# A change to a kernel

A Trainium2 kernel in raw Bass for eight cores. Each change is traced through the code before it is run; then its result is given, and at the end why.

## The inputs

The reference program's inputs, by name, type and shape, before any split over the cores:

~~~text
L0_attn_x: float32 [4, 1024, 128]
L0_attn_ln_w: float32 [128]
L0_attn_ln_b: float32 [128]
L0_attn_W_in: float32 [128, 512]
L0_attn_conv_w: float32 [256, 1, 4]
L0_attn_conv_b: float32 [256]
L0_attn_W_xproj: float32 [256, 136]
L0_attn_W_dt: float32 [8, 256]
L0_attn_b_dt: float32 [256]
L0_attn_A_log: float32 [256, 64]
L0_attn_D: float32 [256]
L0_attn_W_out: float32 [256, 128]
L0_ffn_wqkv: float32 [2, 128, 1536]
L0_ffn_q_scale: float32 [2, 64]
L0_ffn_k_scale: float32 [2, 64]
L0_ffn_wo: float32 [2, 512, 128]
L0_ffn_ln_g: float32 [2, 128]
L0_ffn_ln_b: float32 [2, 128]
L0_ffn_w1: float32 [2, 128, 682]
L0_ffn_b1: float32 [2, 682]
L0_ffn_w2: float32 [2, 341, 128]
L0_ffn_b2: float32 [2, 128]
L0_c: float32 [4, 128]
L0_wmod: float32 [128, 768]
~~~

## The kernel

This version passes the check below. Parts that the changes do not touch are left out, as marked.

~~~python
from contextlib import ExitStack
import numpy as np
import concourse.bass as bass
from concourse import mybir
F32 = mybir.dt.float32
BF16 = mybir.dt.bfloat16
ALU = mybir.AluOpType
ACT = mybir.ActivationFunctionType
AX = mybir.AxisListType.X
P = 128
BATCHES = 4
CORES = 8
PARTS = CORES // BATCHES
L = 1024
BANK = 512
NC2 = L // BANK
D = 128
HALVES = 2
DI = HALVES * P
NS = 64
TAPS = 4
RANK = D // 16
GRP = 32
NG = 2 * NS // GRP
LAYERS = 2
HEADS = 8
DH = 64
WIN = 64
# ... lines 29 to 32 left out
FROWS = [min(P, HID - P * f) for f in range(FB)]
OWN = 9 * WIN
REACH = LAYERS * (WIN + 2)
HALO = 4
LIVE = OWN + HALO
WARM = L - LIVE
OFF = L - OWN
LW = LIVE // NC2
KEPT = L - OWN
assert OWN - REACH + HALO >= KEPT and LIVE % NC2 == 0
AW = OWN + WIN
CW = AW // NC2
A0 = L - AW
# ... lines 46 to 51 left out
CCOLS = [(WIN - HALO, CW), (CW, AW)]
FCOLS = [(WIN, CW), (CW, AW)]
TILES = BANK // P
T_BLOCKS = 4
T_PAIRS = T_BLOCKS // 2
TURNED = T_BLOCKS * P
UPRIGHT = LIVE - TURNED
# ... lines 59 to 71 left out
SILU = "silu_and_others"
# ... lines 73 to 76 left out
class Steps:
    def __init__(self, eng, sem):
        self.eng, self.sem, self.k = eng, sem, 0
    def done(self, inst):
        inst.then_inc(self.sem, 1)
        self.k += 1
        return self.k
    def wait(self, k=None):
        self.eng.wait_ge(self.sem, self.k if k is None else k)
# ... lines 86 to 97 left out
WO_BANKS = (5, 4)
W2_BANKS = (3, 5)
# ... lines 100 to 103 left out
def adaln_block(nc, x, vecs, W_in, conv_w, W_xproj, W_dt, A_log, W_out, wqkv, wo, w1, w2, wmod,
# ... lines 105 to 107 left out
    with ExitStack() as ctx:
        def sb(name, shape, dt=F32):
            return ctx.enter_context(nc.sbuf_tensor(name, shape, dt))
        def sem(name):
            return ctx.enter_context(nc.semaphore(name))
        ps = ctx.enter_context(nc.psum_tensor("ps", [P, 8, BANK], F32))
        def banks(first, n=NC2, rows=slice(0, P)):
            return ps[rows, first:first + n, :].rearrange("p a b -> p (a b)")
        ident = sb("ident", [P, P])
        ident16 = sb("ident16", [P, P], BF16)
        centre = sb("centre", [P, P])
        mean_col = sb("mean_col", [P, 1])
        ln_var = sb("ln_var", [P, NC2, CWIN])
        rstd = sb("rstd", [P, NC2, CWIN])
        minus_half = sb("minus_half", [P, 1])
        xT = sb("xT", [P, L])
        hres = sb("hres", [P, L])
        hf = sb("hf", [P, AW])
        lnA = sb("lnA", [P, L])
# ... lines 127 to 132 stand in the diff
        vec_s = sb("vec_s", [P, sum(VECS.values())])
        at, col = {}, 0
        for name, width in VECS.items():
            at[name], col = vec_s[:, col:col + width], col + width
        qv = at["qk"].rearrange("p (l a) -> p l a", a=4)
        b1s = at["b1"].rearrange("p (l a f) -> p l a f", a=2, f=FB)
        epsv = sb("epsv", [P, 5])
        heads = sb("heads", [P, 2, GRP])
        unhead = sb("unhead", [P, P])
        mask = sb("mask", [P, 2, BANK], BF16)
        ARENA = 35700
        arena = sb("arena", [P, ARENA])
# ... lines 145 to 152 left out
        zs = carve3(HALVES, LIVE)
        zt = carve3(T_BLOCKS, DI)
        gated_t = carve3(T_BLOCKS, DI)
# ... lines 156 to 209 left out
        hs = carve(AW)
        fs = carve(AW)
        gbuf = carve3(FB, CW)
        abuf = carve3(FB, CW)
        qbd = carve(PAIRS * (NWIN + 1) * P).rearrange("p (a w n) -> p a w n", a=PAIRS, w=NWIN + 1)
        kT = carve3(PAIRS, AW)
        vtok = carve3(NWIN, INNER)
        oT = carve3(PAIRS, OWN)
        qcos = carve3(2, CW)
        qsin = carve3(2, CW)
        qsq = carve3(SQUARES, CW)
        ex, pT, pr = (carve3(2, BANK) for _ in range(3))
        nlog = carve(CW)
        ninv = carve(CW)
        nrest = carve(CW)
        nmax = carve3(2, PAIRS)
        qinv = carve3(NWIN + 1, PAIRS)
        ssum = carve3(2, PAIRS)
# ... lines 228 to 241 stand in the diff
        b_in = [sem(f"b_in{k}") for k in range(ROWS_B)]
        mod_loads = [(wmod_s, wmod), (ident[:], k_ident)]
        x_in = [s["x0_in"], s["x1_in"]]
        mamba_loads = [(w_in, W_in),
                       (convw, conv_w[0:P].rearrange("d o k -> o (d k)").broadcast_to([P, P * TAPS])),
                       (conv_cols, conv_w[P:DI].rearrange("d o k -> d (o k)")),
                       (A, A_log.rearrange("(m p) n -> p m n", p=P)),
# ... lines 249 to 261 left out
        def table(act, name):
            act.sem_inc(s["marks"], 1)
            act.preload_act_table_set(name)
        block = ctx.enter_context(nc.Block())
        @block.sync
        def _(sp):
            for ch in range(NC2):
                sp.dma_start(xT[:, ch * BANK:(ch + 1) * BANK], x[:, ch * BANK:(ch + 1) * BANK]).then_inc(x_in[ch], 16)
            for dst, src in mod_loads:
                sp.dma_start(dst, src).then_inc(s["mod_in"], 16)
            for dst, src in mamba_loads:
                sp.dma_start(dst, src).then_inc(s["mamba_in"], 16)
            for dst, src in layer_loads(0):
                sp.dma_start(dst, src).then_inc(weights_in[0], 16)
            sp.dma_start(heads[:], k_heads).then_inc(s["consts_in"], 16)
            def b_load(G):
                sp.dma_start(B_row[G % ROWS_B], b_rows[G:G + 1].broadcast_to([P, L])).then_inc(b_in[G % ROWS_B], 16)
            sp.wait_ge(s["bc_ok"], NC2)
            sp.dma_start(b_rows, bc[0:NS]).then_inc(s["b_out"], 16)
            sp.dma_start(c_rows, bc[NS:2 * NS, WARM:T0]).then_inc(s["c_out"], 16)
# ... lines 282 to 285 left out
            sp.dma_start(C_up, c_rows.unsqueeze(0).broadcast_to([P, NS, UPRIGHT])).then_inc(s["c_in"], 16)
            for G in range(2, ROWS_B):
                b_load(G)
            for G in range(ROWS_B, NS):
                sp.wait_ge(s["dbu_ok"], G - ROWS_B + 1)
                sp.wait_ge(s["dbp_ok"], HALVES * (G - ROWS_B + 1))
                b_load(G)
            sp.wait_ge(s["batch_ok"], NC2)
            for dst, src in layer_loads(1):
                sp.dma_start(dst, src).then_inc(weights_in[1], 16)
            for l in range(LAYERS):
                sp.wait_ge(s["v_ok"], ATILES * (l + 1) + 2)
                sp.dma_start(vtok[0:WIN, 1:NWIN:2, :], vtok[WIN:P, 0:NWIN - 1:2, :]).then_inc(s["v_moved"], 16)
                sp.dma_start(vtok[WIN:P, 1:NWIN:2, :], vtok[0:WIN, 2:NWIN:2, :]).then_inc(s["v_moved"], 16)
            for ch, (c0, c1) in enumerate(FCOLS):
                sp.wait_ge(s["end_ok"], ch + 1)
                sp.dma_start(out[:, c0 - WIN:c1 - WIN], xT[:, A0 + c0:A0 + c1]).then_inc(s["stored"], 16)
            sp.wait_ge(s["stored"], 16 * NC2)
        @block.tensor
        def _(pe):
# ... lines 306 to 315 left out
            def deviations(src, waits):
                for ch in range(NC2):
                    pe.wait_ge(*waits[ch])
                    x_ch = src(ch)
                    pe.matmul(ps[:, 4 + ch, 0:x_ch.shape[1]], centre[:], x_ch, start=True, stop=True)\
                        .then_inc(s["ln_dev"], 1)
            def ln_variances(q):
                for ch in range(NC2):
                    pe.wait_ge(s["ln_sq"], NC2 * q + ch + 1)
                    variances(6 + ch, lnB, ch * BANK, LN_WIDTHS[q]).then_inc(s["ln_var_ps"], 1)
            def ln_roots(q):
                for ch in range(NC2):
                    pe.wait_ge(s["ln_rstd"], NC2 * q + ch + 1)
                    on_all_rows(6 + ch, ch, LN_WIDTHS[q]).then_inc(s["ln_bc"], 1)
            def chunk(ap, ch, width=BANK, first=0):
                return ap[:, first + ch * width:first + (ch + 1) * width]
# ... lines 332 to 359 left out
            for ch in range(NC2):
                pe.wait_ge(s["xn_ok"], ch + 1)
                pe.matmul(ps[:, 2 + ch, :], w_in[:, P:DI], chunk(xn, ch, first=TAPS - 1), start=True, stop=True)\
                    .then_inc(s["xi_ps"], 1)
# ... lines 364 to 366 left out
            for ch in range(NC2):
# ... lines 368 to 370 left out
                mm.then_inc(s["xc_ps"], 1)
            pe.wait_ge(s["conv_ok"], 1)
            for m in range(HALVES):
                for k in (1, 0):
                    pe.wait_ge(s["u_ok"], HALVES - k)
# ... lines 376 to 384 left out
            pe.wait_ge(s["ln_kept"], NC2 * 2)
            for ch in range(NC2):
                bc_rows(ch)
            pe.wait_ge(s["ln_bc"], NC2 * 2)
            pe.wait_ge(s["xn_ok"], NC2)
# ... lines 390 to 393 left out
            mm.then_inc(s["z_ps"], 1)
# ... lines 395 to 398 left out
            mm.then_inc(s["z_ps"], 1)
# ... lines 400 to 404 left out
            mm.then_inc(s["ct_ps"], 1)
# ... lines 406 to 416 left out
            mm.then_inc(s["y_acc"], 1)
            def turn_pair(G, k):
                bank = ps[:, HT_BANK if G < NS - 1 or k == 0 else 6, :]
                pe.wait_ge(s["h_ok"], HALVES * (G + 1))
                if G or k:
                    if G < NS - 1 or k == 0:
                        pe.wait_ge(s["ht_ok"], T_PAIRS * G + k)
                for b in range(2):
                    for m in range(HALVES):
                        tokens = slice(UPRIGHT + (2 * k + b) * P, UPRIGHT + (2 * k + b + 1) * P)
                        mm = pe.transpose(bank[:, b * DI + m * P:b * DI + (m + 1) * P], hst[G % STATES][:, m, tokens],
                                          ident[:])
                mm.then_inc(s["ht_ps"], 1)
            def sum_pair(G, k):
                pe.wait_ge(s["ht_ok"], T_PAIRS * G + k + 1)
                pe.matmul(ps[:, k, :], ident[:], turned_C[(T_PAIRS * G + k) % TURNS], start=False, stop=False,
                          skip_group_check=True).then_inc(s["yt_acc"], 1)
            def sum_upright(G):
                pe.wait_ge(s["hc_ok"], G + 1)
                pe.wait_ge(s["dbu_ok"], min(G + 5, NS))
                pe.matmul(ps[:, UP_BANK, 0:HALVES * UPRIGHT], ident[:], up_C[G % 2].rearrange("p a n -> p (a n)"),
                          start=False, stop=False, skip_group_check=True).then_inc(s["y_up"], 1)
            for G in range(NS):
                turn_pair(G, 0)
                if G:
                    sum_pair(G - 1, 1)
                    sum_upright(G - 1)
                turn_pair(G, 1)
# ... lines 445 to 452 stand in the diff
                    for m in range(HALVES):
                        mm = pe.transpose(ps[:, 7 - 4 * k, m * DI + b * P:m * DI + (b + 1) * P],
                                          gated_t[:, 2 * k + b, m * P:(m + 1) * P], ident[:])
                mm.then_inc(s["back_ps"], 1)
            for ch in range(NC2):
                pe.wait_ge(s["gated"], ch + 1)
                if ch == 0:
# ... lines 460 to 466 stand in the diff
            ln_roots(2)
            def project(l, st):
                ch, j = st // BLOCKS, st % BLOCKS
                c0, c1 = CCOLS[ch]
                col = (j // PAIRS) * INNER + (j % PAIRS) * P
                if j == 0:
                    pe.wait_ge(s["hs_ok"], NC2 * l + ch + 1)
                pe.wait_ge(s["halves_ok"], STEPS * l + st + 1)
                pe.matmul(ps[:, st % 2, 0:c1 - c0], w_qkv[l][:, col:col + P], hs[:, c0:c1], start=True, stop=True)
                pe.matmul(ps[:, 2 + st % 2, 0:c1 - c0], w_rot[l][:, col:col + P], hs[:, c0:c1],
                          start=True, stop=True).then_inc(s["qk_ps"], 1)
            def values(l, t):
                n = ATILES * l + t
                pe.wait_ge(s["v_ok"], n + 1)
                pe.matmul(ps[:, 6 + n % 2, :], hs[:, t * P:(t + 1) * P], w_qkv[l][:, 2 * INNER:],
                          start=True, stop=True).then_inc(s["v_ps"], 1)
            def norms(l, st):
# ... lines 484 to 492 left out
            def query_norms(l, ch):
                pe.wait_ge(s["norm_min"], NC2 * l + ch + 1)
                c0 = CCOLS[ch][0]
                for w in range(max(ch * CWIN, 1), (ch + 1) * CWIN):
                    cols = slice(w * WIN - c0, (w + 1) * WIN - c0)
# ... lines 498 to 502 left out
            def inverse(l, f):
                ch, hp = f // PAIRS, f % PAIRS
                pe.wait_ge(s["norm_min"], NC2 * l + ch + 1)
                rows = slice(hp * GRP, (hp + 1) * GRP)
# ... lines 507 to 533 left out
            def weigh(l, w):
# ... lines 535 to 539 left out
                for hp in range(PAIRS):
                    for h in range(2):
                        head = slice(hp * P + h * DH, hp * P + (h + 1) * DH)
                        mm = pe.matmul(ps[h * DH:(h + 1) * DH, 4, hp * WIN:(hp + 1) * WIN], vtok[:, w, head],
                                       pT[:, n % 2, head], start=True, stop=True, skip_group_check=True)
                mm.then_inc(s["o_ps"], 1)
            def ffn(l, what, ch, f):
                K = NC2 * l + ch
                c0, c1 = FCOLS[ch]
                width = c1 - c0
                if what == "wo":
                    pe.wait_ge(s["o_ok"], NWIN * l + c1 // WIN)
                    if K and ch == 0:
                        pe.wait_ge(s["f_in"], K)
                    for hp in range(PAIRS):
                        mm = pe.matmul(ps[:, WO_BANKS[ch], 0:width], w_o[l][:, hp, :], oT[:, hp, c0 - WIN:c1 - WIN],
                                       start=(hp == 0), stop=(hp == PAIRS - 1))
                    mm.then_inc(s["wo_ps"], 1)
                if what == "dev":
                    pe.wait_ge(s["fs_ok"], K + 1)
                    if ch:
                        pe.wait_ge(s["f_in"], K)
                    pe.matmul(ps[:, 5, 0:width], centre[:], fs[:, c0:c1], start=True, stop=True).then_inc(s["f_dev"], 1)
                if what == "var":
                    pe.wait_ge(s["f_sq"], K + 1)
                    pe.wait_ge(s["f_kept"], K + 1)
                    variances(5, fsq, 0, width).then_inc(s["f_var"], 1)
                if what == "norm":
                    pe.wait_ge(s["f_rstd"], K + 1)
                    on_all_rows(5, ch, width).then_inc(s["f_bc"], 1)
                if what == "ag":
                    rows, o = FROWS[f], f * P
# ... lines 572 to 578 stand in the diff
                        pe.wait_ge(s["ff_ok"], FB * K + before)
                    pe.matmul(ps[0:rows, a_bank, 0:width], w_1[l][:, o:o + rows], fin[:, c0:c1], start=True, stop=True)
                    pe.matmul(ps[0:rows, g_bank, 0:width], w_1[l][:, HID + o:HID + o + rows], fin[:, c0:c1],
                              start=True, stop=True).then_inc(s["ag_ps"], 1)
                if what == "w2":
                    for k, rows in enumerate(FROWS):
                        pe.wait_ge(s["ff_ok"], FB * K + k + 1)
                        mm = pe.matmul(ps[:, W2_BANKS[ch], 0:width], w_2[l][0:rows, k, :], abuf[0:rows, k, 0:width],
                                       start=(k == 0), stop=(k == FB - 1))
                    mm.then_inc(s["w2_ps"], 1)
# ... lines 589 to 591 left out
            for l in range(LAYERS):
# ... lines 593 to 628 left out
        def _(act):
            own = Steps(act, s["act_step"])
            def ln_squares(q):
                width = LN_WIDTHS[q]
                for ch in range(NC2):
                    act.wait_ge(s["ln_dev"], NC2 * q + ch + 1)
                    act.activation(lnB[:, ch * BANK:ch * BANK + width], ps[:, 4 + ch, 0:width],
                                   ACT.Square).then_inc(s["ln_sq"], 1)
            def ln_eps(q):
                tiles = len(blocks_of(LN_WIDTHS[q]))
                for ch in range(NC2):
                    act.wait_ge(s["ln_var_ps"], NC2 * q + ch + 1)
                    act.activation(ln_var[:, ch, 0:tiles], ps[:, 6 + ch, 0:tiles], ACT.Identity, bias=epsv[:, 0:1]).then_inc(s["ln_eps"], 1)
# ... lines 642 to 644 left out
            act.activation(silu_c[:], at["c"], ACT.Silu).then_inc(s["silu_c"], 1)
# ... lines 646 to 650 left out
            act.copy(w_xT, ps[0:RANK, 0, 0:DI]).then_inc(s["wxt_ok"], 1)
            act.wait_ge(s["wstep_ps"], 1)
            act.copy(w_step.rearrange("p a n -> p (a n)"), ps[:, 1, 0:HALVES * DI]).then_inc(s["wstep_ok"], 1)
            for m, src, ready in ((1, u[:, 1, :], (s["conv_ok"], 1)), (0, banks(0), (s["xc_ps"], NC2))):
                act.wait_ge(*ready)
                act.activation(u[:, m, :], src, ACT.Silu, bias=at["conv_b"][:, m:m + 1]).then_inc(s["u_ok"], 1)
            act.wait_ge(s["mamba_in"], 16 * len(mamba_loads))
            table(act, EXP)
            own.done(act.activation(A, A, ACT.Exp))
            own.wait()
            act.mul(A, A, -1.0).then_inc(s["a_ok"], 1)
            for m in range(HALVES):
                act.wait_ge(s["dt_ps"], m + 1)
                act.activation(spY[:, m, :], banks(2 - 2 * m), ACT.Abs, bias=at["b_dt"][:, m:m + 1])\
                    .then_inc(s["sp_abs"], 1)
                act.wait_ge(s["sp_abs"], m + 1)
                act.activation(spY[:, m, :], spY[:, m, :], ACT.Exp, scale=-1.0).then_inc(s["sp_y"], 1)
                act.wait_ge(s["sp_y"], m + 1)
                act.activation(spT[:, m, :], spY[:, m, :], ACT.Identity, scale=-0.25, bias=epsv[:, 4:5])\
                    .then_inc(s["sp_t"], 1)
                act.activation(banks(2 - 2 * m), banks(2 - 2 * m), ACT.Relu, bias=at["b_dt"][:, m:m + 1])\
                    .then_inc(s["sp_relu"], 1)
            act.wait_ge(s["sp_y"], HALVES)
# ... lines 674 to 684 stand in the diff
                if G:
                    act.wait_ge(s["h_ok"], HALVES * (G - 1) + m + 1)
                act.activation(decay(m), steps[:, m, :], ACT.Exp, scale=A[:, m, G:G + 1]).then_inc(s["da_ok"], 1)
            def turned_outputs(G, k):
                n = T_PAIRS * G + k
                bank = ps[:, HT_BANK if G < NS - 1 or k == 0 else 6, :]
                act.wait_ge(s["ht_ps"], n + 1)
                if n >= TURNS:
                    act.wait_ge(s["yt_acc"], n - TURNS + 1)
# ... lines 694 to 696 left out
                o.then_inc(s["ht_ok"], 1)
            act.wait_ge(s["sp_ok"], HALVES)
            act.wait_ge(s["zs_ok"], 2)
            act.wait_ge(s["ct_ok"], 1)
            table(act, EXP)
            act.wait_ge(s["a_ok"], 1)
            for m in range(HALVES):
                act.wait_ge(s["tail_ok"], m + 1)
                decays(0, m)
            decays(1, 0)
            for G in range(1, NS):
                decays(G, 1)
                turned_outputs(G - 1, 0)
# ... lines 710 to 719 stand in the diff
            act.copy(zs[:, :, UPRIGHT:UPRIGHT + 2 * P], ps[:, 7, :].rearrange("p (a n) -> p a n", a=HALVES))\
                .then_inc(s["gated"], 1)
            ln_squares(2)
            ln_eps(2)
            def squares(l, st):
                n = STEPS * l + st
                act.wait_ge(s["qk_ps"], n + 1)
# ... lines 727 to 730 left out
            def value_copy(l, t):
                n = ATILES * l + t
                act.wait_ge(s["v_ps"], n + 1)
                act.copy(vtok[:, 2 * t, :], ps[:, 6 + n % 2, :]).then_inc(s["v_ok"], 1)
# ... lines 735 to 746 left out
            def exps(l, w):
# ... lines 748 to 750 left out
                for hp in range(PAIRS):
                    cols = slice(hp * P, (hp + 1) * P)
# ... lines 753 to 755 left out
            def turned(l, w):
# ... lines 757 to 759 left out
                act.copy(pT[:, n % 2, :], ps[:, 2 + n % 2, :]).then_inc(s["pt_ok"], 1)
            def ffn(l, what, ch, f):
                K = NC2 * l + ch
                width = FCOLS[ch][1] - FCOLS[ch][0]
                if what == "dev":
                    act.wait_ge(s["f_dev"], K + 1)
                    act.activation(fsq[:, 0:width], ps[:, 5, 0:width], ACT.Square).then_inc(s["f_sq"], 1)
                if what == "var":
                    act.wait_ge(s["f_var"], K + 1)
                    tiles = len(blocks_of(width))
                    act.activation(ln_var[:, ch, 0:tiles], ps[:, 5, 0:tiles], ACT.Identity, bias=epsv[:, 0:1]).then_inc(s["f_eps"], 1)
                if what == "ag":
                    rows = FROWS[f]
                    act.wait_ge(s["ag_ps"], FB * K + f + 1)
                    if f == 0 and K:
                        act.wait_ge(s["ff_ok"], FB * K)
                    act.activation(gbuf[0:rows, f, 0:width], ps[0:rows, row_banks(ch, f, l == LAYERS - 1)[1], 0:width],
                                   ACT.Gelu, bias=b1s[0:rows, l, 1, f:f + 1]).then_inc(s["g_ok"], 1)
# ... lines 778 to 821 left out
        def _(dve):
            own = Steps(dve, s["vec_step"])
            def ln_cols(q, ch):
                return slice(ch * BANK, ch * BANK + LN_WIDTHS[q])
            def ln_keep(q):
                width = LN_WIDTHS[q]
                for ch in range(NC2):
                    dve.wait_ge(s["ln_sq"], NC2 * q + ch + 1)
                    dve.tensor_copy(lnA[:, ln_cols(q, ch)], ps[:, 4 + ch, 0:width]).then_inc(s["ln_kept"], 1)
            def ln_end(q, dst, scale, shift, inc, off=0, chunks=range(NC2)):
                n = LN_WIDTHS[q]
                for ch in chunks:
                    cols = ln_cols(q, ch)
                    dve.wait_ge(s["ln_kept"], NC2 * q + ch + 1)
                    dve.wait_ge(s["ln_bc"], NC2 * q + ch + 1)
                    own.done(dve.tensor_tensor(lnA[:, cols], lnA[:, cols], ps[:, 6 + ch, 0:n], ALU.mult))
                    own.wait()
                    part = dst[:, ch * n:(ch + 1) * n]
                    if ch == 0 and off:
                        own.done(dve.tensor_scalar(part, lnA[:, cols], scale, shift, ALU.mult, ALU.add))
                        own.wait()
                        dve.tensor_scalar(part[:, 0:off], part[:, 0:off], at["flag"], None, ALU.mult).then_inc(s[inc], 1)
                    else:
                        dve.tensor_scalar(part, lnA[:, cols], scale, shift, ALU.mult, ALU.add).then_inc(s[inc], 1)
# ... lines 846 to 851 left out
            dve.memset(epsv[:, 4:5], 1.0 / 3.0)
            dve.memset(xn[:, 0:TAPS - 1], 0.0).then_inc(s["consts_ok"], 1)
            ln_keep(0)
            dve.wait_ge(s["mod_ps"], 1)
            dve.tensor_copy(mod[:], ps[:, 0, 0:6]).then_inc(s["mod_sb"], 1)
            dve.wait_ge(s["mod_sb"], 1)
            for j in range(2):
# ... lines 859 to 864 stand in the diff
                own.done(dve.tensor_scalar(gtmp[:, j, 0:1], g, -1.0, None, ALU.mult))
                own.wait()
                own.done(dve.tensor_tensor(gtmp[:, j, 0:1], gtmp[:, j, 0:1], g, ALU.max))
                own.done(dve.tensor_scalar(gtmp[:, j, 1:2], g, 0.0, 2.0, ALU.is_ge, ALU.mult))
# ... lines 869 to 877 stand in the diff
                dve.tensor_tensor(w_taps[:, k, :], w_in[:, 0:P], cw[:, k, :], ALU.mult)
            for m in range(HALVES):
                own.done(dve.tensor_scalar(diagD[:, m, :], ident[:], at["D"][:, m:m + 1], None, ALU.mult))
            own.wait()
            dve.sem_inc(s["prep_ok"], 1)
            dve.tensor_copy(ident16[:], ident[:]).then_inc(s["ident16_ok"], 1)
            ln_keep(1)
            ln_end(1, xn[:, TAPS - 1:], at["ln_w"], at["ln_b"], "xn_ok", off=OFF)
            conv, xi = u[:, 1, :], banks(2)
            dve.wait_ge(s["xi_ps"], NC2)
            own.done(dve.tensor_scalar(conv, xi, conv_cols[:, TAPS - 1:TAPS], None, ALU.mult))
            for k in range(1, TAPS):
                own.wait()
                last = dve.scalar_tensor_tensor(conv[:, k:], xi[:, 0:L - k], conv_cols[:, TAPS - 1 - k:TAPS - k],
                                                conv[:, k:], ALU.mult, ALU.add)
                if k < TAPS - 1:
                    own.done(last)
                else:
                    last.then_inc(s["conv_ok"], 1)
            def series(m):
# ... lines 898 to 900 left out
                own.wait()
                own.done(dve.scalar_tensor_tensor(t, t, -0.5, y, ALU.add, ALU.mult))
                own.wait()
                own.done(dve.scalar_tensor_tensor(t, t, 1.0, y, ALU.add, ALU.mult))
            def step_sizes(m):
# ... lines 906 to 908 left out
                own.wait()
# ... lines 910 to 913 left out
                own.wait()
                dve.sem_inc(s["up_free"], 1)
            def tails(m):
                last = WARM - 1
                dve.memset(steps[:, m, last:WARM], 0.0)
                dve.tensor_tensor_scan(steps[:, m, last - 1::-1], epsv[:, 1:2].broadcast_to([P, last]),
                                       delta_w[:, m, last:0:-1], 0.0, ALU.mult, ALU.add).then_inc(s["tail_ok"], 1)
            def step_inputs(m):
                for d, first, last in ((delta_w[:, m, :], 0, WARM), (steps[:, m, WARM:OFF], WARM, OFF)):
                    dve.scalar_tensor_tensor(du[:, m, first:last], d, at["flag"], u[:, m, first:last], ALU.mult, ALU.mult)
                dve.tensor_tensor(du[:, m, OFF:], steps[:, m, OFF:], u[:, m, OFF:], ALU.mult).then_inc(s["du_ok"], 1)
            series(0)
            for ch in range(NC2):
                dve.wait_ge(s["bc_ps"], ch + 1)
                dve.tensor_copy(bc[:, ch * BANK:(ch + 1) * BANK], ps[:, 4 + ch, :]).then_inc(s["bc_ok"], 1)
# ... lines 929 to 936 left out
            own.wait()
            def early(G):
                dve.wait_ge(b_in[G % ROWS_B], 16 * (G // ROWS_B + 1))
                if G == 2:
                    dve.wait_ge(s["y_acc"], 1)
                if G > 4:
                    dve.wait_ge(s["y_up"], G - 4)
                row = B_row[G % ROWS_B][:, 0:EARLY].unsqueeze(1).broadcast_to([P, HALVES, EARLY])
                dve.tensor_tensor(dBu[G % 3][:, :, 0:EARLY], du_ps, row, ALU.mult).then_inc(s["dbu_ok"], 1)
            def reduce(G, m):
                dve.wait_ge(s["dbu_ok"], G + 1)
                dve.wait_ge(s["dbp_ok"], HALVES * G + m + 1)
                dve.wait_ge(s["da_ok"], HALVES * G + m + 1)
                warm = dBu[G % 3][:, m, 0:WARM]
                return own.done(dve.scalar_tensor_tensor(warm, decay(m)[:, 0:WARM], 1.0, warm, ALU.mult, ALU.mult,
                                                         accum_out=start[:, G % 2, m:m + 1]))
            def scan(G, m, summed):
                own.wait(summed)
                if G >= STATES:
                    dve.wait_ge(s["ht_ps"], T_PAIRS * (G - STATES + 1))
                    dve.wait_ge(s["hc_ok"], G - STATES + 1)
                dve.tensor_tensor_scan(hst[G % STATES][:, m, :], decay(m)[:, WARM:], dBu[G % 3][:, m, WARM:],
                                       start[:, G % 2, m:m + 1], ALU.mult, ALU.add).then_inc(s["h_ok"], 1)
            for G in range(2):
                early(G)
            for G in range(NS):
                summed = reduce(G, 0)
                if G + 2 < NS:
                    early(G + 2)
                scan(G, 0, summed)
# ... lines 967 to 977 stand in the diff
            dve.wait_ge(s["back_ps"], 2)
            dve.wait_ge(s["gated"], 1)
            dve.tensor_copy(zs[:, :, UPRIGHT + 2 * P:], ps[:, 3, :].rearrange("p (a n) -> p a n", a=HALVES))\
                .then_inc(s["gated"], 1)
# ... lines 982 to 987 stand in the diff
            dve.sem_inc(s["halves_ok"], 2)
# ... lines 989 to 999 stand in the diff
                ch, j = st // BLOCKS, st % BLOCKS
                n = STEPS * l + st
                t = 2 * (j // PAIRS)
                c0, c1 = CCOLS[ch]
                if st == 0:
                    dve.wait_ge(weights_ok[l], N_SCALED)
# ... lines 1006 to 1009 left out
                dve.tensor_tensor(qcos[:, st % 2, 0:c1 - c0], ps[:, st % 2, 0:c1 - c0], tables[l][:, t, c0:c1], ALU.mult)
                dve.tensor_tensor(qsin[:, st % 2, 0:c1 - c0], ps[:, 2 + st % 2, 0:c1 - c0], tables[l][:, t + 1, c0:c1],
                                  ALU.mult).then_inc(s["halves_ok"], 1)
            def norm_piece(l, ch, k):
# ... lines 1014 to 1018 left out
                if k == 1:
                    own.wait()
                    own.done(dve.tensor_tensor(t, t, y, ALU.mult))
                if k == 2:
                    own.wait()
                    own.done(dve.scalar_tensor_tensor(y, t, -3.0, y, ALU.add, ALU.mult))
                if k == 3:
                    own.wait()
                    dve.tensor_scalar(y, y, -0.5, 1e12, ALU.mult, ALU.min).then_inc(s["norm_min"], 1)
            def second_head(l, st):
                ch, j = st // BLOCKS, st % BLOCKS
                q0, (c0, c1) = FCOLS[ch][0], CCOLS[ch]
                rows, win = slice(DH, P), "p (w i) -> p w i"
                dve.wait_ge(s["qbd_ok"], 1)
                dve.wait_ge(s["halves_ok"], STEPS * l + st + 3)
                dve.tensor_tensor(qbd[rows, j, q0 // WIN:c1 // WIN, WIN:],
                                  qcos[rows, st % 2, q0 - c0:c1 - c0].rearrange(win, i=WIN),
                                  qsin[rows, st % 2, q0 - c0:c1 - c0].rearrange(win, i=WIN), ALU.add).then_inc(s["q_ok"], 1)
# ... lines 1037 to 1041 left out
            def scaled(l, f):
                ch, hp = f // PAIRS, f % PAIRS
                c0, c1 = CCOLS[ch]
# ... lines 1045 to 1047 left out
                dve.tensor_tensor(kk, kk, ps[:, 6 + f % 2, 0:c1 - c0], ALU.mult).then_inc(s["k_ok"], 1)
            def row_max(l, w):
# ... lines 1050 to 1054 left out
                own.wait()
                dve.tensor_tensor(m, m, qinv[:, w + 1, :], ALU.mult).then_inc(s["max_ok"], 1)
            def row_sum(l, w):
                n = NWIN * l + w
                dve.wait_ge(s["exp_ok"], n + 3)
                dve.tensor_reduce(ssum[:, n % 2, :], ex[:, n % 2, :].rearrange("p (a j) -> p a j", j=P),
                                  AX, ALU.add).then_inc(s["sum_ok"], 1)
# ... lines 1062 to 1066 left out
            def head_out(l, w):
                dve.wait_ge(s["o_ps"], NWIN * l + w + 3)
                dve.tensor_copy(oT[:, :, w * WIN:(w + 1) * WIN],
                                ps[:, 4, 0:PAIRS * WIN].rearrange("p (a i) -> p a i", i=WIN)).then_inc(s["o_ok"], 1)
            def ffn(l, what, ch, f):
                K = NC2 * l + ch
                c0, c1 = FCOLS[ch]
# ... lines 1074 to 1084 stand in the diff
                if what == "norm":
                    dve.wait_ge(s["f_kept"], K + 1)
# ... lines 1087 to 1095 stand in the diff
                    dve.wait_ge(s["g_ok"], FB * K + f + 1)
                    if f == 0 and K:
                        dve.wait_ge(s["w2_ps"], K)
                    dve.scalar_tensor_tensor(abuf[0:rows, f, 0:width],
                                             ps[0:rows, row_banks(ch, f, l == LAYERS - 1)[0], 0:width],
                                             b1s[0:rows, l, 0, f:f + 1], gbuf[0:rows, f, 0:width], ALU.add, ALU.mult)\
# ... lines 1102 to 1119 stand in the diff
                        scaled(l, f)
                    if st < STEPS:
                        halves(l, st)
                    if 0 < (st - 1) % BLOCKS + 1 <= PAIRS and st:
                        second_head(l, st - 1)
                    for k in DVE_NORM_AT.get(st, ()):
                        norm_piece(l, 0, k)
# ... lines 1127 to 1156 left out
        def _(pool):
            def layer_norm(q):
                tiles = len(blocks_of(LN_WIDTHS[q]))
                for ch in range(NC2):
                    pool.wait_ge(s["ln_eps"], NC2 * q + ch + 1)
                    pool.tensor_tensor(rstd[:, ch, 0:tiles], ln_var[:, ch, 0:tiles],
                                       minus_half[:, 0:1].broadcast_to([P, tiles]), ALU.pow)\
                        .then_inc(s["ln_rstd"], 1)
            pool.memset(minus_half[:], -0.5).then_inc(s["pool_step"], 1)
            pool.wait_ge(s["pool_step"], 1)
# ... lines 1167 to 1170 left out
                layer_norm(q)
            pool.wait_ge(weights_in[0], 16 * N_LOADS)
            pool.wait_ge(s["xn_ok"], NC2)
            for a in range(2):
                pool.tensor_copy(head_halves(w_rot[0])[:, :, a, :], head_halves(w_qkv[0])[:, :, 1 - a, :])\
                    .then_inc(weights_ok[0], 1)
            for t in range(4):
# ... lines 1178 to 1183 stand in the diff
                    if G >= 3:
                        pool.wait_ge(s["h_ok"], HALVES * (G - 3) + m + 1)
                    pool.tensor_tensor(dBu[G % 3][:, m, EARLY:], du[:, m, EARLY:], B_row[G % ROWS_B][:, EARLY:], ALU.mult)\
                        .then_inc(s["dbp_ok"], 1)
            def upright_outputs(G):
                pool.wait_ge(s["h_ok"], HALVES * (G + 1))
                if G >= 2:
                    pool.wait_ge(s["y_up"], G - 1)
                row = C_up[:, G, :].unsqueeze(1).broadcast_to([P, HALVES, UPRIGHT])
                pool.tensor_tensor(up_C[G % 2], hst[G % STATES][:, :, 0:UPRIGHT], row, ALU.mult).then_inc(s["hc_ok"], 1)
# ... lines 1194 to 1196 left out
            pool.wait_ge(s["y_acc"], 1)
            inject(2)
            pool.wait_ge(s["c_in"], 16)
            for G in range(NS):
# ... lines 1201 to 1203 left out
            pool.wait_ge(s["hc_ok"], NS)
# ... lines 1205 to 1209 left out
            def raw(l, st):
                ch, j = st // BLOCKS, st % BLOCKS
                hp, n = j % PAIRS, STEPS * l + st
                c0, c1 = CCOLS[ch]
# ... lines 1214 to 1217 left out
                else:
                    q0, rows, win = FCOLS[ch][0], slice(0, DH), "p (w i) -> p w i"
# ... lines 1220 to 1224 left out
            def probs(l, w):
# ... lines 1226 to 1228 left out
                pool.tensor_tensor(pr[:, n % 2, :].rearrange("p (a j) -> p a j", j=P),
                                   ex[:, n % 2, :].rearrange("p (a j) -> p a j", j=P),
                                   srec[:, n % 2, :].unsqueeze(2).broadcast_to([P, PAIRS, P]),
                                   ALU.mult).then_inc(s["prob_ok"], 1)
            def ffn(l, what, ch, f):
                K = NC2 * l + ch
                width = FCOLS[ch][1] - FCOLS[ch][0]
                if what == "var":
                    tiles = len(blocks_of(width))
                    pool.wait_ge(s["f_eps"], K + 1)
                    pool.tensor_tensor(rstd[:, ch, 0:tiles], ln_var[:, ch, 0:tiles],
                                       minus_half[:, 0:1].broadcast_to([P, tiles]), ALU.pow)\
                        .then_inc(s["f_rstd"], 1)
# ... lines 1242 to 1269 left out
        for f, rows in enumerate(FROWS):
# ... lines 1271 to 1276 left out
def constants(part):
    ident = np.eye(P, dtype=np.float32)
# ... lines 1279 to 1287 left out
    own = np.where(j <= i, np.float32(0), no)
# ... lines 1289 to 1315 left out
    for core in range(CORES):
# ... lines 1317 to 1330 left out
    for core in range(CORES):
# ... lines 1332 to 1338 left out
~~~

## The check

Each version is built for the chip and then run in the instruction-level simulator with its race detector on. The run must end, and the outputs must be finite and agree with the reference within bounds. A version can fail by a data race, a semaphore race, a deadlock, NaN or inf, wrong values, a read of memory that it has not written, or a refusal by the build. The simulator fills memory that was never written with NaN and refuses most reads of bytes that still belong to an earlier tile.

## Change 1, to the kernel above

~~~diff
--- before.py
+++ after.py
@@ -127,6 +127,7 @@
         lnB = sb("lnB", [P, L])
         fin = sb("fin", [P, AW])
         mod = sb("mod", [P, 6])
+        early_mod = sb("early_mod", [P, 2])
         gate = sb("gate", [P, 2])
         gtmp = sb("gtmp", [P, 2, 2])
         silu_c = sb("silu_c", [P, 1])
@@ -228,14 +229,14 @@
         srec = carve3(2, PAIRS)
         fdev, fsq = lnB[:, 0:CW], lnB[:, BANK:BANK + CW]
         names = """consts_in centre_in x0_in x1_in vecs_in warm_up mod_in mamba_in attn_in silu_c mod_ps mod_sb consts_ok prep_ok a_ok
-            ln_dev ln_sq ln_var_ps ln_eps ln_rstd ln_bc ln_kept hres_ok xn_ok xi_ps conv_ok xc_ps z_ps u_ok zs_ok
+            ln_dev ln_sq ln_var_ps ln_eps ln_rstd ln_bc ln_kept hres_ok gate_ok xn_ok xi_ps conv_ok xc_ps z_ps u_ok zs_ok
             wxt_ps wxt_ok wstep_ps wstep_ok bc_ps bc_ok b_out c_out c_in dt_ps sp_abs sp_y sp_t sp_relu sp_ok du_ok up_free up_acc
-            ct_ps ct_ok dbu_ok dbp_ok tail_ok da_ok h_ok hc_ok y_acc ht_ps ht_ok yt_acc y_up silu_z gated gated_t back_ps gated_up
+            ct_ps ct_ok dbu_ok dbp_ok tail_ok da_ok h_ok hc_ok y_acc ht_ps ht_ok yt_acc y_up gated gated_t back_ps gated_up
             mix_ps x1_ok batch_ok
             ident16_ok qbd_ok w0_in w1_in w0_ok w1_ok hs_ok v_ps v_ok v_moved qk_ps sq_ok ss_ps halves_ok raw_ok
             norm_log norm_exp norm_min inv_ps qcol_ps q_ok k_ok
             sim_ps max_ok exp_ok sum_ok rsum_ok prob_ok pt_ps pt_ok o_ps o_ok wo_ps attn_ok fs_ok
-            f_dev f_sq f_kept f_var f_eps f_rstd f_bc f_norm f_in ag_ps g_ok ff_ok w2_ps f_out
+            f_dev f_sq f_kept f_var f_eps f_rstd f_bc f_norm f_in rest_sum rest_ok ag_ps g_ok ff_ok w2_ps f_out
             end_ok stored
             vec_step act_step pool_step marks""".split()
         s = {n: sem(n) for n in names}
@@ -445,8 +446,7 @@
                 sum_pair(G, 0)
             sum_pair(NS - 1, 1)
             sum_upright(NS - 1)
-            for ch in range(NC2):
-                pe.matmul(ps[:, 4 + ch, 0:LW], ident[:], chunk(hres, ch, LW, WARM), start=True, stop=False)
+            pe.wait_ge(s["h_ok"], HALVES * NS)
             for k in range(T_PAIRS):
                 pe.wait_ge(s["gated_t"], k + 1)
                 for b in range(2):
@@ -460,7 +460,7 @@
                     pe.wait_ge(s["gated_up"], 1)
                 for m in range(HALVES):
                     mm = pe.matmul(ps[:, 4 + ch, 0:LW], w_out[:, m, :], chunk(zs[:, m, :], ch, LW),
-                                   start=False, stop=(m == HALVES - 1))
+                                   start=(m == 0), stop=(m == HALVES - 1))
                 mm.then_inc(s["mix_ps"], 1)
             deviations(lambda ch: chunk(xT, ch, CW, A0), [(s["x1_ok"], ch + 1) for ch in range(NC2)])
             ln_variances(2)
@@ -572,7 +572,10 @@
                     a_bank, g_bank = row_banks(ch, f, l == LAYERS - 1)
                     pe.wait_ge(s["f_in"], K + 1)
                     if f == 0 and K:
-                        pe.wait_ge(s["f_out"], K + 1)
+                        if K <= NC2 * (LAYERS - 1):
+                            pe.wait_ge(s["f_out"], K + 1)
+                        else:
+                            pe.wait_ge(s["end_ok"], K - NC2 * (LAYERS - 1))
                     apart = row_banks(ch, 1, l == LAYERS - 1) != row_banks(ch, 0, l == LAYERS - 1)
                     before = f - 1 if apart else f
                     if before > 0:
@@ -674,11 +677,12 @@
             table(act, LOG)
             for m in range(HALVES):
                 act.activation(spL[:, m, :], spY[:, m, :], ACT.Ln, bias=epsv[:, 1:2]).then_inc(s["sp_ok"], 1)
+            table(act, SILU)
             act.wait_ge(s["z_ps"], 1)
-            act.copy(zt.rearrange("p a n -> p (a n)"), banks(6)).then_inc(s["zs_ok"], 1)
+            act.activation(zt.rearrange("p a n -> p (a n)"), banks(6), ACT.Silu).then_inc(s["zs_ok"], 1)
             act.wait_ge(s["z_ps"], 2)
-            act.copy(zs[:, :, 0:UPRIGHT], ps[:, 4, 0:HALVES * UPRIGHT].rearrange("p (a n) -> p a n", a=HALVES))\
-                .then_inc(s["zs_ok"], 1)
+            act.activation(zs[:, :, 0:UPRIGHT], ps[:, 4, 0:HALVES * UPRIGHT].rearrange("p (a n) -> p a n", a=HALVES),
+                           ACT.Silu).then_inc(s["zs_ok"], 1)
             act.wait_ge(s["ct_ps"], 1)
             act.copy(C_cols.rearrange("p a n -> p (a n)"), ps[:, 5, 0:T_BLOCKS * NS]).then_inc(s["ct_ok"], 1)
             def decays(G, m):
@@ -710,10 +714,6 @@
                 if G + 1 < NS:
                     decays(G + 1, 0)
                 turned_outputs(G - 1, 1)
-            table(act, SILU)
-            act.activation(zt.rearrange("p a n -> p (a n)"), zt.rearrange("p a n -> p (a n)"), ACT.Silu)\
-                .then_inc(s["silu_z"], 1)
-            act.activation(zs[:, :, 0:UPRIGHT], zs[:, :, 0:UPRIGHT], ACT.Silu).then_inc(s["silu_z"], 1)
             for k in range(T_PAIRS):
                 turned_outputs(NS - 1, k)
             act.wait_ge(s["back_ps"], 1)
@@ -859,6 +859,8 @@
                 one = mod[:, 1 + 3 * j:2 + 3 * j]
                 own.done(dve.tensor_scalar(one, one, 1.0, None, ALU.add))
             own.wait()
+            for j in range(2):
+                dve.tensor_scalar(early_mod[:, j:j + 1], mod[:, 3 + j:4 + j], at["flag"], None, ALU.mult)
             ln_end(0, hres, mod[:, 1:2], mod[:, 0:1], "hres_ok")
             for j in range(2):
                 g = mod[:, 2 + 3 * j:3 + 3 * j]
@@ -869,9 +871,9 @@
                 own.wait()
                 own.done(dve.tensor_scalar(gtmp[:, j, 0:1], gtmp[:, j, 0:1], 0.25, None, ALU.max))
                 own.wait()
-                own.done(dve.scalar_tensor_tensor(gate[:, j:j + 1], gtmp[:, j, 1:2], -1.0, gtmp[:, j, 0:1],
-                                                  ALU.add, ALU.mult))
-            own.wait()
+                dve.scalar_tensor_tensor(gate[:, j:j + 1], gtmp[:, j, 1:2], -1.0, gtmp[:, j, 0:1],
+                                         ALU.add, ALU.mult).then_inc(s["gate_ok"], 1)
+            dve.wait_ge(s["gate_ok"], 2)
             dve.wait_ge(s["mamba_in"], 16 * len(mamba_loads))
             cw = convw.rearrange("p (d k) -> p k d", k=TAPS)
             for k in range(TAPS):
@@ -967,11 +969,11 @@
                 summed = reduce(G, 1)
                 scan(G, 1, summed)
             for k in range(T_PAIRS):
-                dve.wait_ge(s["silu_z"], 1)
+                dve.wait_ge(s["zs_ok"], 1)
                 dve.wait_ge(s["yt_acc"], T_PAIRS * (NS - 1) + k + 1)
                 dve.tensor_tensor(gated_t[:, pair_of(k), :].rearrange("p a n -> p (a n)"), ps[:, k, :],
                                   zt[:, pair_of(k), :].rearrange("p a n -> p (a n)"), ALU.mult).then_inc(s["gated_t"], 1)
-            dve.wait_ge(s["silu_z"], 2)
+            dve.wait_ge(s["zs_ok"], 2)
             dve.wait_ge(s["y_up"], NS)
             dve.tensor_tensor(zs[:, :, 0:UPRIGHT], ps[:, UP_BANK, 0:HALVES * UPRIGHT].rearrange("p (a n) -> p a n", a=HALVES),
                               zs[:, :, 0:UPRIGHT], ALU.mult).then_inc(s["gated_up"], 1)
@@ -982,6 +984,7 @@
             for ch in range(NC2):
                 cols = slice(WARM + ch * LW, WARM + (ch + 1) * LW)
                 dve.wait_ge(s["mix_ps"], ch + 1)
+                dve.wait_ge(s["pool_step"], 3)
                 dve.scalar_tensor_tensor(xT[:, cols], ps[:, 4 + ch, 0:LW], gate[:, 0:1], xT[:, cols],
                                          ALU.mult, ALU.add).then_inc(s["x1_ok"], 1)
             ln_keep(2)
@@ -989,11 +992,28 @@
             for name in ("k_ok", "f_out", "o_ok"):
                 dve.sem_inc(s[name], 1)
             dve.memset(hs[DH:P, 0:1], 0.0)
-            def shift(ch):
-                c0, c1 = ch * CW, (ch + 1) * CW
-                dve.tensor_copy(hs[0:DH, c0:c1], hf[0:DH, c0:c1])
-                c0 = max(c0, 1)
-                dve.tensor_copy(hs[DH:P, c0:c1], hf[DH:P, c0 - 1:c1 - 1]).then_inc(s["hs_ok"], 1)
+            dve.memset(fs[DH:P, 0:WIN + 1], 0.0)
+            def shifted(ch, make, dst, inc):
+                c0, c1 = ch
+                make(dst[0:DH, c0:c1], slice(0, DH), c0, c1)
+                last = min(c1, AW - 1)
+                make(dst[DH:P, c0 + 1:last + 1], slice(DH, P), c0, last).then_inc(s[inc], 1)
+            def block_norm(ch):
+                n, cols = CW, ln_cols(2, ch)
+                dve.wait_ge(s["ln_kept"], NC2 * 2 + ch + 1)
+                dve.wait_ge(s["ln_bc"], NC2 * 2 + ch + 1)
+                own.done(dve.tensor_tensor(lnA[:, cols], lnA[:, cols], ps[:, 6 + ch, 0:n], ALU.mult))
+                own.wait()
+                def scaled_norm(out, rows, a, b):
+                    at0 = ch * BANK - ch * CW
+                    if a < WIN:
+                        dve.tensor_scalar(out[:, 0:WIN - a], lnA[rows, at0 + a:at0 + WIN], early_mod[rows, 1:2],
+                                          early_mod[rows, 0:1], ALU.mult, ALU.add)
+                        out, a = out[:, WIN - a:], WIN
+                    return dve.tensor_scalar(out, lnA[rows, at0 + a:at0 + b], mod[rows, 4:5], mod[rows, 3:4],
+                                             ALU.mult, ALU.add)
+                shifted((ch * CW, (ch + 1) * CW), scaled_norm, hs, "hs_ok")
+                scaled_norm(hf[:, ch * CW:(ch + 1) * CW], slice(0, P), ch * CW, (ch + 1) * CW).then_inc(s["batch_ok"], 1)
             def second_heads(n):
                 return n // BLOCKS * PAIRS + min(n % BLOCKS, PAIRS) if n > 0 else 0
             def halves(l, st):
@@ -1074,11 +1094,11 @@
                 width = c1 - c0
                 if what == "wo":
                     dve.wait_ge(s["wo_ps"], K + 1)
-                    dve.tensor_tensor(hf[:, c0:c1], hf[:, c0:c1], ps[:, WO_BANKS[ch], 0:width], ALU.add).then_inc(s["attn_ok"], 1)
-                    dve.wait_ge(s["attn_ok"], K + 1)
-                    dve.tensor_copy(fs[0:DH, c0:c1], hf[0:DH, c0:c1])
-                    a, b = c0 + (ch > 0), min(c1 + 1, AW)
-                    dve.tensor_copy(fs[DH:P, a:b], hf[DH:P, a - 1:b - 1]).then_inc(s["fs_ok"], 1)
+                    def attended(out, rows, a, b):
+                        return dve.tensor_tensor(out, hf[rows, a:b], ps[rows, WO_BANKS[ch], a - c0:b - c0], ALU.add)
+                    shifted((c0, c1), attended, fs, "fs_ok")
+                    dve.wait_ge(s["fs_ok"], K + 1)
+                    attended(hf[:, c0:c1], slice(0, P), c0, c1).then_inc(s["attn_ok"], 1)
                 if what == "dev":
                     dve.wait_ge(s["f_sq"], K + 1)
                     dve.tensor_copy(fdev[:, 0:width], ps[:, 5, 0:width]).then_inc(s["f_kept"], 1)
@@ -1087,9 +1107,18 @@
                     dve.wait_ge(s["f_bc"], K + 1)
                     dve.tensor_tensor(fdev[:, 0:width], fdev[:, 0:width], ps[:, 5, 0:width], ALU.mult)\
                         .then_inc(s["f_norm"], 1)
+                    if l == LAYERS - 1:
+                        dve.wait_ge(s["attn_ok"], K + 1)
+                        rest = hf[:, c0:c1]
+                        dve.tensor_scalar(rest, rest, at["b2"][:, l:l + 1], gate[:, 1:2], ALU.add, ALU.mult)\
+                            .then_inc(s["rest_sum"], 1)
                     dve.wait_ge(s["f_norm"], K + 1)
                     dve.tensor_scalar(fin[:, c0:c1], fdev[:, 0:width], at["ln_g"][:, l:l + 1],
                                       at["ln_b2"][:, l:l + 1], ALU.mult, ALU.add).then_inc(s["f_in"], 1)
+                    if l == LAYERS - 1:
+                        dve.wait_ge(s["rest_sum"], ch + 1)
+                        own_cols = xT[:, A0 + c0:A0 + c1]
+                        dve.tensor_tensor(own_cols, own_cols, hf[:, c0:c1], ALU.add).then_inc(s["rest_ok"], 1)
                 if what == "ag":
                     rows = FROWS[f]
                     dve.wait_ge(s["ag_ps"], FB * K + f + 1)
@@ -1102,18 +1131,21 @@
                         .then_inc(s["ff_ok"], 1)
                 if what == "w2":
                     dve.wait_ge(s["w2_ps"], K + 1)
-                    dve.scalar_tensor_tensor(hf[:, c0:c1], ps[:, W2_BANKS[ch], 0:width], at["b2"][:, l:l + 1], hf[:, c0:c1],
-                                             ALU.add, ALU.add).then_inc(s["f_out"], 1)
-                    dve.wait_ge(s["f_out"], K + 2)
+                    dve.wait_ge(s["attn_ok"], K + 1)
                     if l < LAYERS - 1:
-                        shift(ch)
+                        def layer_out(out, rows, a, b):
+                            return dve.scalar_tensor_tensor(out, ps[rows, W2_BANKS[ch], a - c0:b - c0],
+                                                            at["b2"][rows, l:l + 1], hf[rows, a:b], ALU.add, ALU.add)
+                        shifted((c0, c1), layer_out, hs, "hs_ok")
+                        dve.wait_ge(s["hs_ok"], NC2 + K + 1)
+                        layer_out(hf[:, c0:c1], slice(0, P), c0, c1).then_inc(s["f_out"], 1)
                     else:
-                        dve.scalar_tensor_tensor(xT[:, A0 + c0:A0 + c1], hf[:, c0:c1], gate[:, 1:2],
+                        dve.wait_ge(s["rest_ok"], ch + 1)
+                        dve.scalar_tensor_tensor(xT[:, A0 + c0:A0 + c1], ps[:, W2_BANKS[ch], 0:width], gate[:, 1:2],
                                                  xT[:, A0 + c0:A0 + c1], ALU.mult, ALU.add).then_inc(s["end_ok"], 1)
             for ch in range(NC2):
-                ln_end(2, hf, mod[:, 4:5], mod[:, 3:4], "batch_ok", off=WIN, chunks=(ch,))
-                dve.wait_ge(s["batch_ok"], ch + 1)
-                shift(ch)
+                block_norm(ch)
+            dve.wait_ge(s["batch_ok"], NC2)
             for l in range(LAYERS):
                 for st in range(STEPS + 1):
                     for f in SCALED_AT.get(st, ()):
@@ -1178,6 +1210,12 @@
                 pool.tensor_tensor(tables[0][:, t, :], tables[0][:, t, :], qv[:, 0, t:t + 1].broadcast_to([P, AW]),
                                    ALU.mult).then_inc(weights_ok[0], 1)
             pool.wait_ge(weights_ok[0], N_SCALED)
+            pool.wait_ge(s["gate_ok"], 1)
+            pool.wait_ge(s["ln_dev"], NC2 * 2)
+            pool.tensor_tensor(hres[:, WARM:], hres[:, WARM:], gate[:, 0:1].broadcast_to([P, LIVE]), ALU.mult)\
+                .then_inc(s["pool_step"], 1)
+            pool.wait_ge(s["pool_step"], 2)
+            pool.tensor_tensor(xT[:, WARM:], xT[:, WARM:], hres[:, WARM:], ALU.add).then_inc(s["pool_step"], 1)
             def inject(G):
                 pool.wait_ge(b_in[G % ROWS_B], 16 * (G // ROWS_B + 1))
                 for m in range(HALVES):
~~~

### Trace

**Step 1. The hunks in order.**
- `early_mod` [P, 2] is a new SBUF tensor of 8 bytes per partition.
- `gate_ok`, `rest_sum` and `rest_ok` are new semaphores; `silu_z` goes.
- PE: the identity matmuls of `hres` into banks 4 and 5 go, an `h_ok` wait comes, and the mix group now opens with `start=(m == 0)`.
- PE "ag": the `f_out` wait becomes an `end_ok` wait for K = 3.
- ACT: Silu is applied while `zt` and `zs` leave PSUM; the late in-place Silu goes.
- DVE: `early_mod` is written; `gate` increments `gate_ok`; the gating waits use `zs_ok`; the x1 update also waits `pool_step` 3.
- DVE: `shift` becomes `shifted`, `block_norm`, `attended` and `layer_out`; part of `fs` gets a memset; the last layer's residual is added early.
- Pool: `hres *= gate`, then `xT += hres`, over columns WARM to the end.

**Step 2. The mix group on PE.** Do banks 4 and 5 start properly without the `hres` matmul? LW = 580/2 = 290 fp32, inside one bank of 512. Two matmuls run per chunk: m = 0 has `start=True`, m = 1 has `stop=True`. The new writes come later than the removed matmuls did, after the DVE read of `UP_BANK`. The sum stays equal: x + gate·(h + mamba) is now (x + gate·h) + gate·mamba. The added `h_ok` wait of HALVES·NS repeats the one in `turn_pair(NS-1, ·)`, so it cannot block.

**Step 3. The Pool residual.** Who wrote `gate`, `hres` and `xT`, and who still reads them? `gate_ok` ≥ 1 follows the write of `gate[:, 0:1]`. `ln_dev` reaches 4 after the second pair of deviation matmuls, whose results go into the normalisation of `hres`; the first pair read `xT`. The call lines for q = 0 and 1 are left out. The multiply raises `pool_step` from 1 to 2, Pool waits 2, and the add raises it to 3. DVE waits 3 before `scalar_tensor_tensor(xT[:, cols], ...)`. The Trainium skill's GPSIMD page says consecutive Pool instructions do not order the Q7 cores; here a semaphore stands between the two, and each core handles its own partitions. All operands are in SBUF. That part holds.

**Step 4. Silu.** Is the right table active? `table(act, SILU)` precedes both activations, and `table(act, EXP)` precedes the decays. `zs_ok` gets two increments, from ACT alone. DVE waits 1 for `zt` and 2 for `zs`, matching the order of writes. No printed wait on `silu_z` remains.

**Step 5. `early_mod` and `block_norm`.** `own.wait()` precedes the `early_mod` writes, so `mod[:, 4]` already holds 1 + scale. The load wait for `flag` lies in left-out lines. For ch = 0, a = 0 < 64: columns 0 to 63 use `early_mod`, then `out[:, 64:]` uses `mod`. That gives flag·(scale·x + shift), as before. For ch = 1, at0 = 512 − 320 = 192, so a = 320 reads `lnA` column 512, which is right. The second half writes `hs[DH:P, 1:321]`, then with last = 639 `hs[DH:P, 321:640]`; column 0 is zeroed by the memset.

**Step 6. The zeroed `fs` column.** `fs[DH:P, 64]` used to take `hf[:, 63]` and is now 0. With flag 0, `hf[:, 63]` was 0 anyway. With flag 1, KEPT = 448 puts the first kept column at 192, and the file's own bound, 576 − 132 + 4 = 448, counts valid data from column 60 plus 132, which is also 192. Column 64 after the first attention lies inside that margin. Values are not disturbed.

**Step 7. The "ag" wait.** `f_out` starts at 1 through `sem_inc` and now gains only two increments, in layer 0, ending at 3. K = 1 waits 2, K = 2 waits 3, and K = 3 waits `end_ok` ≥ 3 − 2 = 1. Every value can be reached, so no deadlock shows here.

**Step 8. "wo" into "dev", K = 0.** This path moves an increment relative to a PSUM read. On PE, `WO_BANKS = (5, 4)`, so chunk 0's projection writes `ps[:, 5, 0:256]` (columns 64 to 320) and increments `wo_ps`. On DVE:
- `shifted((c0, c1), attended, fs, "fs_ok")` issues two adds that read `ps[rows, 5, ...]`; the second carries `fs_ok` += 1.
- `dve.wait_ge(s["fs_ok"], K + 1)` passes at 1.
- `attended(hf[:, c0:c1], slice(0, P), c0, c1)` then reads `ps[0:128, 5, 0:256]` a third time and increments `attn_ok`.

Can PE reach bank 5 before that third read ends? Its "dev" branch is printed whole: `pe.wait_ge(s["fs_ok"], K + 1)`, then `if ch: pe.wait_ge(s["f_in"], K)`, then `pe.matmul(ps[:, 5, 0:width], centre[:], fs[:, c0:c1], start=True, ...)`. For ch = 0 the only wait there is `fs_ok` ≥ 1. The increment that releases the third DVE instruction also releases the matmul overwriting the bank it reads. `attn_ok` is waited only on DVE in every printed line.

In the old code the single PSUM read came first, was confirmed through `attn_ok`, and `fs_ok` followed the copies out of `hf`; `fs_ok` therefore covered the release of bank 5. Now it does not. The Trainium skill's PSUM page says any two engines on one bank and quadrant at the same time collide, and that the hardware does not arbitrate. Here even the bytes are the same. The call sites on PE are left out, but no printed line there orders `dev` behind `attn_ok`.

**Step 9. The other chunk.** For ch = 1, "wo" is in bank 4 and "dev" in bank 5, so the third read does not meet that matmul. The case returns at K = 2, ch = 0 of layer 1. Chunk 0 is thus exposed in both layers.

**Step 10. The same pattern in "w2".** `hs_ok` now precedes the last `layer_out` read of bank 3 (ch = 0). `project(1, 1)` writes bank 3 after waiting `hs_ok` 3 and a `halves_ok` value already reached. However, PE's "ag" for K = 1 waits `f_out` 2, which follows that read; only if chunk 1's "ag" is issued before layer 1's `project(1, 1)` would that wait protect bank 3. Whether another matmul takes bank 5 after chunk 1 lies in left-out lines.

**Step 11. The last layer.** `rest` is changed in place only after `attn_ok` K + 1, `rest_sum` ch + 1 precedes the add to `xT`, and `rest_ok` ch + 1 precedes the final update. (hf + b2)·gate + x + w2·gate equals the earlier result. This part is sound.

**Step 12. Weighing.** The residual split, Silu move, shifts and counters trace clean. The fault is the read of bank 5 into `hf` after `fs_ok`, unordered against the deviation matmul in the same bank. It is unordered on every schedule of the printed code and is met in the first layer's chunk 0, ahead of any wrong value it could cause in `hf`. The forecast is a data race on PSUM bank 5 between VectorE and TensorE.

Verdict before the run: it fails with a data race (chance of passing: 4 in 100).

### Result

The version failed with a data race.

~~~text
PsumBankConflict: PSUM bank conflict (core 0): PE WRITE(ps) and the earlier DVE READ(ps) both use PSUM bank 5, partitions 0-31, and nothing orders them: the earlier instruction is DVE instruction #510 and engine PE is only synchronized with DVE instructions through #509.
Prior Instruction I-5277 : DVE TensorTensor wait:S[fs_ok]>=1 out=[dt.float32@hf_set+64:[[640, 128], [1, 256]]] in=[dt.float32@hf_set+64:[[640, 128], [1, 256]], dt.float32@ps_set+2560:[[4096, 128], [1, 256]]] op=AluOpType.add  update:S[attn_ok]++1
Current Instruction I-1959 :  PE Matmult wait:S[fs_ok]>=1 out=[dt.float32@ps_set+2560:[[4096, 128], [1, 256]]] in=[dt.float32@arena_set+7402:[[35700, 128], [1, 256]], dt.float32@centre_set:[[128, 128], [1, 128]]] start_tensor_calc=True stop_tensor_calc=True tile_size=(128, 128) tile_position=(0, 0)  update:S[f_dev]++1
~~~

## Trying a fix

Step 8 found this fault. I-5277, DVE #510, is its third read; PE's I-1959 knows DVE only through #509, which raised `fs_ok`. PE must wait for `attn_ok`, for both chunks. Step 10's pattern gets the matching `f_out` wait before `project` reuses banks in layer 1.

~~~diff
--- before.py
+++ after.py
@@ -472,4 +472,6 @@
                 if j == 0:
                     pe.wait_ge(s["hs_ok"], NC2 * l + ch + 1)
+                    if l:
+                        pe.wait_ge(s["f_out"], NC2 * (l - 1) + ch + 2)
                 pe.wait_ge(s["halves_ok"], STEPS * l + st + 1)
                 pe.matmul(ps[:, st % 2, 0:c1 - c0], w_qkv[l][:, col:col + P], hs[:, c0:c1], start=True, stop=True)
@@ -558,4 +560,5 @@
                 if what == "dev":
                     pe.wait_ge(s["fs_ok"], K + 1)
+                    pe.wait_ge(s["attn_ok"], K + 1)
                     if ch:
                         pe.wait_ge(s["f_in"], K)
~~~

Each `attn_ok` count comes from the last PSUM read of its chunk, so the deviation matmul now follows it. In layer 1 the `f_out` waits are 2 and 3, both raised by layer 0's "w2", and DVE raises both semaphores without needing PE in between, so no deadlock should arise. The remaining risk is a second race that the early stop hid, likely in left-out lines or between DVE accesses to `hf`. Chance of passing: 80 in 100.

The patched version passed the check.

The run confirms that the patched version passes; it was not run on a chip. The chunk 0 wait cures the fault. "for both chunks" is more than it needs: chunk 1 projects into bank 4, "dev" writes bank 5, so that overlap is given up. "the last PSUM read of its chunk" should read the last of the projection; "norm" reads bank 5 later. The `f_out` hunk, untested alone, is not proven needed; it also holds the writes of banks 0 and 2 behind reads of banks 3 and 5.

## Why change 1 failed

The Trainium skill's PSUM page gives the deciding rule: a TensorE write and a VectorE read in one bank and quadrant must be ordered. Before the change one add read the bank, DVE waited for its `attn_ok`, and the copies that raised `fs_ok` came afterwards, so `fs_ok` covered the read.

By that page an overlap on a chip raises `PSUM_COLLISION` and gives colliding reads wrong data, so harm is possible there; not run.

The trace in hindsight. The forecast was right. Step 8 decided it: it ran "wo" into "dev" at K = 0 and saw that the increment which "releases the third DVE instruction also releases the matmul".

Step 2 leaned on the left-out value of `UP_BANK`, step 3 on left-out deviation calls, step 5 on the unseen load wait for `flag`. Step 10's counts hold (`hs_ok` 3; `f_out` 2 after the bank 3 read), but its closing depends on the left-out order of PE's calls, and the message does not settle it. The patched version's `f_out` wait at j = 0 of layer 1 puts the later write of bank 3 after the chunk 0 read whatever that order; no run tells whether it was needed. Step 9's return at K = 2 follows from the printed code; no message shows it, not run.

To carry over. When one PSUM read is split into several, check that the other engine, before it overwrites that bank, waits for a count raised by the last of the reads, by a later compute instruction or drain of the reading engine, or behind a wait that covers that read; a count raised by an earlier read is not enough alone.
